# A change to a kernel

A Trainium2 kernel in Tile. Each change is traced through the code before it is run; then its result is given, and at the end why.

## The inputs

From the reference program:

~~~python
kernel_name = 'mk_decoder_preln_d2_seqx_r4_f7aed9'
~~~

The reference program's inputs, by name, type and shape:

~~~text
x: float32 [64, 128, 256]
ctx_1024: float32 [64, 128, 256]
mask_BxS2_fk1: float32 [64, 128]
L0_attn_wq: float32 [256, 256]
L0_attn_wk: float32 [256, 256]
L0_attn_wv: float32 [256, 256]
L0_attn_wo: float32 [256, 256]
L0_attn_bo: float32 [256]
L0_attn_cw1: float32 [16, 32, 1]
L0_attn_cb1: float32 [16, 32]
L0_attn_cw2: float32 [16, 32, 32]
L0_attn_cb2: float32 [16, 32]
L0_attn_cw3: float32 [16, 1, 32]
L0_attn_cb3: float32 [16, 1]
L0_xattn_Wp: float32 [256, 256]
L0_xattn_bp: float32 [256]
L0_ffn_slot_init: float32 [64, 256]
L0_ffn_slot_scale: float32 [64, 1]
L0_ffn_w1: float32 [128, 512]
L0_ffn_b1: float32 [128]
L0_ffn_w2: float32 [64, 128]
L0_ffn_b2: float32 [64]
L0_ffn_gru_wih: float32 [768, 256]
L0_ffn_gru_whh: float32 [768, 256]
L0_ffn_gru_bih: float32 [768]
L0_ffn_gru_bhh: float32 [768]
L0_ffn_wv: float32 [256, 256]
L0_ffn_bv: float32 [256]
L0_ffn_wo: float32 [256, 256]
L0_ffn_bo: float32 [256]
L0_ffn_tau: float32 [1]
L1_attn_Wqkv: float32 [256, 768]
L1_attn_bqkv: float32 [768]
L1_attn_Wproj: float32 [256, 256]
L1_attn_bproj: float32 [256]
L1_attn_w1: float32 [1, 32]
L1_attn_b1: float32 [32]
L1_attn_w2: float32 [32, 16]
L1_attn_b2: float32 [16]
L1_attn_c_param: float32 []
L1_attn_L_multiplier: float32 []
L1_xattn_Wq: float32 [256, 256]
L1_xattn_bq: float32 [256]
L1_xattn_Wk: float32 [256, 256]
L1_xattn_bk: float32 [256]
L1_xattn_Wv: float32 [256, 256]
L1_xattn_bv: float32 [256]
L1_xattn_Wo: float32 [256, 256]
L1_xattn_bo: float32 [256]
L1_ffn_w1: float32 [1024, 256]
L1_ffn_conv_w: float32 [1024, 1, 3]
L1_ffn_conv_b: float32 [1024]
L1_ffn_w2: float32 [256, 1024]
~~~

## The kernel

This version passes the check below. Parts that the changes do not touch are left out, as marked.

~~~python
from contextlib import ExitStack
import numpy as np
import concourse.bacc as bacc
import concourse.bass as bass
import concourse.tile as tile
from concourse import bass_utils, mybir
from concourse.masks import make_identity
F = mybir.dt.float32
BF = mybir.dt.bfloat16
AF = mybir.ActivationFunctionType
ALU = mybir.AluOpType
AX = mybir.AxisListType
D = 256
H = 16
DH = 16
S = 128
WIN = 7
SLOTS = 64
GB = 4
HID = 1024
MAGIC = 12582912.0
NEG = -1.0e30
CONV_PE = (0, 1, 3, 4, 6)
class Ctx:
    pass
def shift_windows(tile_ap, b, c):
    base = tile_ap[:, c, b, 0:S]
    return bass.AP(base.tensor, base.offset, [list(base.ap[0]), [1, WIN], [1, S]])
def shift_windows2(tile_ap, b, th):
    base = tile_ap[:, 0, b, 64 * th : 64 * th + 64]
    return bass.AP(
        base.tensor, base.offset,
        [list(base.ap[0]), [GB * (S + 6), 2], [1, 64], [1, WIN]],
    )
def setup(k):
    nc, a = k.nc, k.a
    res = k.res
    k.x = []
    for g in range(k.G):
        xt = res.tile([S, GB, D], F, name=f"x{g}")
        k.x.append(xt)
        src = a["x"][g * GB : (g + 1) * GB].rearrange("b l d -> l b d")
        if g == 0:
            nc.sync.dma_start(out=xt, in_=src)
    k.ident = res.tile([128, 128], F, name="ident")
    make_identity(nc, k.ident)
    k.identb = res.tile([128, 128], BF, name="identb")
    make_identity(nc, k.identb)
    k.ones = res.tile([128, 128], F, name="ones")
    nc.gpsimd.memset(k.ones, 1.0)
    k.expo = res.tile([128, GB], F, name="expo")
    nc.gpsimd.memset(k.expo, -0.5)
def load(k, pool, name, eng=None):
    ap = k.a[name]
    t = pool.tile(list(ap.shape), F, name="t_" + name)
    (eng or k.nc.sync).dma_start(out=t, in_=ap)
    return t
def load_row(k, pool, name, parts=128):
    ap = k.a[name]
    t = pool.tile([parts, ap.shape[0]], F, name="t_" + name)
    k.nc.gpsimd.dma_start(out=t, in_=ap.partition_broadcast(parts))
    return t
def psum(k):
    return k.ps.tile([128, 512], F, tag="ps", name="ps")
def psum2(k):
    return k.sc.tile([128, 2, 512], F, tag="sc", name="sc")
def ln_stats(k, pool, g):
    nc = k.nc
    st = pool.tile([S, GB, 6], F, tag="ln_st", name="ln_st")
    mv = pool.tile([S, GB, 2], F, tag="ln_mv", name="ln_mv")
    ve = pool.tile([S, GB], F, tag="ln_ve", name="ln_ve")
    rs = pool.tile([S, GB], F, tag="ln_rs", name="ln_rs")
    for b in range(GB):
        nc.vector.bn_stats(st[:, b, :], k.x[g][:, b, :])
        nc.vector.bn_aggr(mv[:, b, :], st[:, b, :])
    nc.vector.tensor_scalar(ve, mv[:, :, 1], 1e-5, None, ALU.add)
    nc.gpsimd.tensor_tensor(rs, ve, k.expo, ALU.pow)
    return mv, rs
def layernorm(k, pool, g, out):
    mv, rs = ln_stats(k, pool, g)
    for b in range(GB):
        k.nc.vector.tensor_scalar(
            out[:, b, 0:D], k.x[g][:, b, :], mv[:, b, 0:1], rs[:, b : b + 1],
            ALU.subtract, ALU.mult,
        )
def transpose_group(k, src, dst):
    nc = k.nc
    for kc in range(2):
        p = psum(k)
        for b in range(GB):
            nc.tensor.transpose(
                p[:, b * S : (b + 1) * S], src[:, b, kc * 128 : (kc + 1) * 128], k.ident
            )
        if kc == 0:
            nc.scalar.copy(dst[:, kc, :], p)
        else:
            nc.vector.tensor_copy(dst[:, kc, :], p)
def project(k, out, w, c0, cn, rhsT, n0, n):
    for kc in range(2):
        k.nc.tensor.matmul(
            out, w[:, kc, c0 : c0 + cn], rhsT[:, kc, n0 : n0 + n],
            start=(kc == 0), stop=(kc == 1),
        )
def out_project(k, out, aT, w):
    for kc in range(2):
        k.nc.tensor.matmul(out, aT[:, kc, :], w[:, kc, :], start=(kc == 0), stop=(kc == 1))
def prep_window(k, pool):
    nc, a = k.nc, k.a
    w = Ctx()
    w.wq = load(k, pool, "a_wq")
    w.wk = load(k, pool, "a_wk")
    w.wv = load(k, pool, "a_wv")
    w.wo = load(k, pool, "a_wo")
    w.bo = load_row(k, pool, "a_bo")
    w.gather = pool.tile([128, GB, GB, 8], F, name="gather")
# ... lines 116 to 120 left out
    w.spread = pool.tile([128, GB, 128], F, name="spread")
    for b in range(GB):
        four = pool.tile([128, 4, GB * 8], F, name="four", tag="four", bufs=1)
# ... lines 124 to 129 left out
    w.conn = pool.tile([128, WIN], F, name="conn")
    n = WIN * H
    with k.tc.tile_pool(name="connw", bufs=1) as cp:
# ... lines 133 to 139 left out
        h1 = cp.tile([n, 32], F, name="h1")
        nc.vector.scalar_tensor_tensor(h1, cw1, pos[:, 0:1], cb1, ALU.mult, ALU.add)
        nc.scalar.activation(h1, h1, AF.Gelu)
        pr = cp.tile([n, 32, 32], F, name="pr")
# ... lines 144 to 147 left out
        h2 = cp.tile([n, 32], F, name="h2")
# ... lines 149 to 152 left out
        cw = cp.tile([n, 1], F, name="cw")
        nc.vector.tensor_reduce(cw, h2, AX.X, ALU.add)
        nc.vector.tensor_tensor(cw, cw, cb3, ALU.add)
        dg = cp.tile([128, n], F, name="dg")
# ... lines 157 to 160 left out
        e = cp.tile([S, WIN, H], F, name="ce")
        pv = p[:, 0:n].rearrange("p (w h) -> p w h", h=H)
        m = cp.tile([S, H], F, name="cm")
# ... lines 164 to 166 left out
        sm = cp.tile([S, H], F, name="csm")
# ... lines 168 to 172 left out
        mine = cp.tile([128, H], F, name="mine")
# ... lines 174 to 179 left out
def window_project(k, w, g, wp, w1, kt, vt):
# ... lines 181 to 186 left out
    xn = w1.tile([S, GB, D], F, tag="xn", name="xn")
    layernorm(k, wp, g, xn)
    nc.gpsimd.tensor_tensor(
        k.x[g], k.x[g], w.bo.unsqueeze(1).to_broadcast([S, GB, D]), ALU.add
    )
    xnT = w1.tile([128, 2, GB * S], F, tag="xnT", name="xnT")
    transpose_group(k, xn, xnT)
    qt = wp.tile([128, 2, GB, S], F, tag="qt", name="qt")
    for c in range(2):
        p = psum(k)
        project(k, p, w.wq, c * 128, 128, xnT, 0, GB * S)
        nc.scalar.activation(
            qt[:, c], p.rearrange("p (b l) -> p b l", l=S), AF.Copy, scale=0.25
        )
        p = psum(k)
        project(k, p, w.wk, c * 128, 128, xnT, 0, GB * S)
        nc.scalar.copy(kt[:, c, :, 3 : 3 + S], p.rearrange("p (b l) -> p b l", l=S))
        p = psum(k)
        project(k, p, w.wv, c * 128, 128, xnT, 0, GB * S)
        nc.scalar.copy(vt[:, c, :, 3 : 3 + S], p.rearrange("p (b l) -> p b l", l=S))
    t = Ctx()
    t.g, t.qt, t.kt, t.vt = g, qt, kt, vt
    t.scp = k.s1.tile([128, 512], F, tag="s1", name="s1")
    return t
def window_products(k, t, b, wp):
    pr = wp.tile([128, 2, WIN, S], F, tag="pr", name="pr")
    for c in range(2):
        k.nc.gpsimd.tensor_tensor(
            pr[:, c], shift_windows(t.kt, b, c),
            t.qt[:, c, b, :].unsqueeze(1).to_broadcast([128, WIN, S]), ALU.mult,
        )
    return pr
def window_scores(k, w, t, b, pr):
    for th in range(2):
        for c in range(2):
            q = 2 * th + c
            k.nc.tensor.matmul(
                t.scp[32 * q : 32 * q + 32, 0 : WIN * 64],
                w.gather[:, b].rearrange("p b h -> p (b h)"),
                pr[:, c, :, 64 * th : 64 * th + 64],
                start=(b == 0), stop=(b == GB - 1),
            )
def window_softmax(k, w, t, wp, w1):
    nc = k.nc
    sv = t.scp[:, 0 : WIN * 64].rearrange("p (w l) -> p l w", l=64)
    def over(x):
        return x.unsqueeze(2).to_broadcast([128, 64, WIN])
    m = wp.tile([128, 64], F, tag="m", name="m")
    nc.vector.tensor_reduce(m, sv, AX.X, ALU.max)
    e = wp.tile([128, 64, WIN], F, tag="e", name="e")
    nc.vector.tensor_tensor(e, sv, over(m), ALU.subtract)
    nc.scalar.activation(e, e, AF.Exp)
    ec = wp.tile([128, 64, WIN], F, tag="ec", name="ec")
    nc.vector.tensor_tensor(ec, e, w.conn.unsqueeze(1).to_broadcast([128, 64, WIN]), ALU.mult)
    se = wp.tile([128, 64], F, tag="se", name="se")
    sc = wp.tile([128, 64], F, tag="scn", name="scn")
    nc.vector.tensor_reduce(se, e, AX.X, ALU.add)
    nc.vector.tensor_reduce(sc, ec, AX.X, ALU.add)
    nc.vector.scalar_tensor_tensor(se, se, 1e-9, sc, ALU.mult, ALU.add)
    nc.vector.reciprocal(se, se)
    t.fw = wp.tile([128, 64, WIN], F, tag="fw", name="fw")
    nc.vector.tensor_tensor(t.fw, ec, over(se), ALU.mult)
def window_values(k, w, t, b, wp):
    nc = k.nc
    oT = wp.tile([128, 2, S], F, tag="oT", name="oT")
    bc = [psum2(k) for _ in range(2)]
    for th in range(2):
        for c in range(2):
# ... lines 255 to 259 left out
    for th in range(2):
        pv = wp.tile([128, 2, 64, WIN], F, tag="pv", name="pv")
# ... lines 262 to 269 left out
def window_out(k, w, t, b, oT):
    xb = k.x[t.g][:, b, :]
    py = psum(k)
    out_project(k, py[:, 0:D], oT, w.wo)
    k.nc.vector.tensor_tensor(xb, py[:, 0:D], xb, ALU.add)
def stage_window(k, w):
    nc = k.nc
    with k.tc.tile_pool(name="wa", bufs=2) as wp, k.tc.tile_pool(name="wa1", bufs=1) as w1:
        pads = []
        for i in range(4):
            pad = w1.tile([128, 2, GB, S + 6], F, name=f"pad{i}")
            nc.gpsimd.memset(pad, 0.0)
            pads.append(pad)
        prev = None
        for g in range(k.G + 1):
            t = None
            if g < k.G:
                i = 2 * (g % 2)
                t = window_project(k, w, g, wp, w1, pads[i], pads[i + 1])
            if prev is not None:
                window_softmax(k, w, prev, wp, w1)
            last = None
            for b in range(GB):
                if t is not None:
                    pr = window_products(k, t, b, wp)
                if prev is not None:
                    oT = window_values(k, w, prev, b, wp)
                if t is not None:
                    window_scores(k, w, t, b, pr)
                if prev is not None:
                    if last is not None:
                        window_out(k, w, prev, b - 1, last)
                    last = oT
            if prev is not None:
                window_out(k, w, prev, GB - 1, last)
            prev = t
class Batch:
    pass
class Heads:
    def __init__(self, paired):
        self.paired = paired
        self.step = S + 16 if paired else S
        self.base = [(self.step * c + 16 if c % 2 else self.step * c) if paired else S * c for c in range(4)]
        self.size = self.base[3] + S + 16
    def head(self, c, r):
        return 8 * (c // 2) + 2 * r + c % 2 if self.paired else 4 * c + r
    def extra(self, nm, r0):
        base = nm[:, 0:1]
        return bass.AP(base.tensor, base.offset + 16 + 32 * r0, [list(base.ap[0]), [32, 2], [self.step, 4]])
def score_burst(k, first, second):
    t = k.sc.tile([128, 4, 512], F, tag="sc", name="sc")
    for c in range(4):
        for rr in range(2):
            for side, job in enumerate((first, second)):
                if job is None:
                    continue
                b, hf = job
                r = hf * 2 + rr
                rows = slice(32 * r, 32 * r + 32)
                st, mv = (b.qt, b.kt) if side == 0 else (b.kt, b.q2)
                k.nc.tensor.matmul(
                    t[:, side * 2 + rr, c * S : (c + 1) * S], st[rows, c, :], mv[rows, c, :],
# ... lines 332 to 334 left out
def score_max(k, pool, t, job, bias_s):
    nc = k.nc
    b, hf = job
    src = t[:, 0:2, :]
    if bias_s is not None:
        sb = pool.tile([S, 2, 512], F, tag="sb", name="sb")
        nc.vector.tensor_tensor(sb, src, bias_s[:, hf * 2 : hf * 2 + 2, :], ALU.add)
        src = sb
    nc.vector.tensor_reduce(
        b.lay.extra(b.nm, hf * 2),
        src.rearrange("p r (c m) -> p r c m", m=S), AX.X, ALU.max, negate=True,
    )
def score_exp(k, pool, w1, t, job, bias_t):
    nc = k.nc
    b, hf = job
    src = t[:, 2:4, :]
    e = (w1 if hf else pool).tile([S, 2, 512], F, tag=f"e{hf}", name=f"e{hf}")
    if bias_t is not None:
        nc.vector.tensor_tensor(e, src, bias_t[:, hf * 2 : hf * 2 + 2, :], ALU.add)
        src = e
    nc.scalar.activation(e, src, AF.Exp)
    b.e[hf] = e
def shift_query(k, pool, b):
    nc = k.nc
    pt = psum(k)
    for c in range(4):
        nc.tensor.transpose(
            pt[:, c * S : (c + 1) * S], b.nm[:, b.lay.base[c] : b.lay.base[c] + S], k.ident
        )
    b.q2 = pool.tile([128, 4, S], F, tag="q2", name="q2")
    nc.vector.tensor_tensor(b.q2, pt.rearrange("p (c l) -> p c l", l=S), b.qt, ALU.add)
def weigh_values(k, pool, b):
    nc = k.nc
    av = psum(k)
    for c in range(4):
        for r in range(4):
            nc.tensor.matmul(
                av[32 * r : 32 * r + 32, c * S : (c + 1) * S], b.va[:, b.lay.head(c, r), :],
                b.e[r // 2][:, r % 2, c * S : (c + 1) * S], start=True, stop=True,
            )
    b.avs = pool.tile([128, 4, S], F, tag="avs", name="avs")
    nc.scalar.copy(b.avs, av.rearrange("p (c l) -> p c l", l=S))
def divide(k, pool, b):
# ... lines 378 to 380 left out
        nc.tensor.transpose(tv[:, c * S : (c + 1) * S], b.avs[:, c, :], k.ident)
    avv = tv.rearrange("p (h i) -> p h i", i=32)
    rec = pool.tile([S, H], F, tag="rec", name="rec")
    nc.vector.reciprocal(rec, avv[:, :, 16])
    if b.row_scale is not None:
        nc.vector.tensor_scalar(rec, rec, b.row_scale, None, ALU.mult)
    b.ao = pool.tile([S, H, DH], F, tag="ao", name="ao")
    nc.vector.tensor_tensor(
        b.ao, avv[:, :, 0:16], rec.unsqueeze(2).to_broadcast([S, H, DH]), ALU.mult
    )
def turn_output(k, pool, b):
    nc = k.nc
    p = psum(k)
    aof = b.ao.rearrange("p h d -> p (h d)")
    for kc in range(2):
        nc.tensor.transpose(p[:, kc * S : (kc + 1) * S], aof[:, kc * 128 : (kc + 1) * 128], k.ident)
    b.aT = pool.tile([128, 2, S], F, tag="aT", name="aT")
    nc.scalar.copy(b.aT, p[:, 0 : 2 * S].rearrange("p (c l) -> p c l", l=S))
def finish_batch(k, b, wo):
    py = psum(k)
    out_project(k, py[:, 0:D], b.aT, wo)
    b.fin(py[:, 0:D])
def attention_stage(k, pool, w1, prep, wo, lay, bias_s=None, bias_t=None):
    nms = []
    for i in range(2):
        t = w1.tile([S, lay.size], F, name=f"negmax{i}")
        k.nc.gpsimd.memset(t, 0.0)
        nms.append(t)
    bs = {}
    def start(n):
        b = bs[n] = prep(n)
        b.lay = lay
        b.nm = nms[n % 2]
        b.e = [None, None]
    def at(j, lag):
        n, odd = divmod(j - lag, 2)
        return bs.get(n) if not odd else None
    start(0)
    for j in range(2 * k.NB + 9):
        n, hf = divmod(j, 2)
        first = (bs[n], hf) if n < k.NB else None
        m, mf = divmod(j - 3, 2)
        second = (bs[m], mf) if 0 <= m < k.NB else None
        if first or second:
            t = score_burst(k, first, second)
            if first:
                score_max(k, w1, t, first, bias_s)
            if second:
                score_exp(k, pool, w1, t, second, bias_t)
        if at(j, 5):
            weigh_values(k, pool, at(j, 5))
        if at(j, 6):
            divide(k, pool, at(j, 6))
        if at(j, 7):
            turn_output(k, pool, at(j, 7))
        if at(j, 8):
            finish_batch(k, bs.pop((j - 8) // 2), wo)
        if hf == 0 and n + 1 < k.NB:
            start(n + 1)
        if hf == 1 and n < k.NB:
            shift_query(k, pool, bs[n])
def load_group(k, pool, g):
    cx = pool.tile([S, GB, D], F, tag="cx", name="cx")
    k.nc.sync.dma_start(
        out=cx, in_=k.a["ctx"][g * GB : (g + 1) * GB].rearrange("b l d -> l b d")
    )
    return cx
def stage_cross0(k, w):
    nc = k.nc
    with k.tc.tile_pool(name="wb", bufs=2) as wp, k.tc.tile_pool(name="wb1", bufs=1) as w1, \
            k.tc.tile_pool(name="wb3", bufs=3) as w3:
        qps, kps, vas = [], [], []
        for i in range(2):
            qp = w1.tile([S, H, 32], F, name=f"qp{i}")
            nc.gpsimd.memset(qp, 0.0)
            nc.gpsimd.memset(qp[:, :, 17:18], 1.0)
            qps.append(qp)
            kp = w1.tile([S, H, 32], F, name=f"kp{i}")
            nc.gpsimd.memset(kp, 0.0)
            nc.gpsimd.memset(kp[:, :, 16:17], 1.0)
            kps.append(kp)
        for i in range(4):
            va = w1.tile([S, H, 32], F, name=f"va{i}")
            nc.gpsimd.memset(va, 0.0)
            nc.gpsimd.memset(va[:, :, 16:17], 1.0)
            vas.append(va)
        cxs = {0: load_group(k, wp, 0)}
        stats = {}
        def prep(bi):
            g, b = divmod(bi, GB)
            if b == 0:
                if g + 1 < k.G:
                    cxs[g + 1] = load_group(k, wp, g + 1)
                mv, rs = ln_stats(k, wp, g)
                r4 = wp.tile([S, GB], F, tag="r4", name="r4")
# ... lines 476 to 479 left out
            qp, kp, va = qps[b % 2], kps[b % 2], vas[b]
            xb = k.x[g][:, b, :]
            nc.vector.tensor_scalar(
                qp[:, :, 0:DH], xb.rearrange("p (h d) -> p h d", d=DH),
                mv[:, b, 0:1], r4[:, b : b + 1], ALU.subtract, ALU.mult,
            )
            xm = wp.tile([S, D], F, tag="xm", name="xm")
            nc.gpsimd.tensor_scalar(xm, w.bp, mk, None, ALU.mult)
            nc.gpsimd.tensor_tensor(xb, xb, xm, ALU.add)
            cv = cxs[g][:, b, :].rearrange("p (h d) -> p h d", d=DH)
            nc.gpsimd.tensor_copy(kp[:, :, 0:DH], cv)
            nc.gpsimd.tensor_copy(kp[:, :, 17], w.mbias[:, bi : bi + 1].to_broadcast([S, H]))
            nc.gpsimd.tensor_scalar(va[:, :, 0:DH], cv, mk, None, ALU.mult)
            t = Batch()
            t.qt = w3.tile([128, 4, S], F, tag="qt", name="qt")
            t.kt = w3.tile([128, 4, S], F, tag="kt", name="kt")
            for src, dst in ((qp, t.qt), (kp, t.kt)):
                p = psum(k)
                sf = src.rearrange("p h i -> p (h i)")
                for c in range(4):
                    nc.tensor.transpose(
                        p[:, c * S : (c + 1) * S], sf[:, c * 128 : (c + 1) * 128], k.ident
                    )
                nc.scalar.copy(dst, p.rearrange("p (c l) -> p c l", l=S))
            t.va, t.row_scale = va, mk
            def fin(y):
                nc.vector.scalar_tensor_tensor(xb, y, mk, xb, ALU.mult, ALU.add)
            t.fin = fin
            return t
        attention_stage(k, wp, w1, prep, w.wp, Heads(False))
def prep_cross0(k, pool):
    nc = k.nc
    w = Ctx()
    w.wp = load(k, pool, "b_wp")
    w.bp = load_row(k, pool, "b_bp")
    w.mask = load(k, pool, "mask")
    w.mbias = pool.tile([S, k.NB], F, name="mbias")
    nc.vector.tensor_scalar(w.mbias, w.mask, 0.0, -1.0e9, ALU.is_equal, ALU.mult)
    return w
def prep_slots(k, pool):
    nc = k.nc
    w = Ctx()
    w.w1 = pool.tile([128, 2, 128], F, name="c_w1x")
    nc.sync.dma_start(out=w.w1, in_=k.a["c_w1"][:, 0:2, :])
    w.w2 = load(k, pool, "c_w2")
    w.wih = load(k, pool, "c_wih")
    w.b2 = load_row(k, pool, "c_b2")
    w.bo = load_row(k, pool, "c_bo")
    w.c1 = pool.tile([128, 1], F, name="c_c1")
    w.itau = pool.tile([128, 1], F, name="c_itau")
    w.wvo = pool.tile([128, 2, D], F, name="c_wvo")
    w.bvo = pool.tile([128, D], F, name="c_bvo")
    w.crz = pool.tile([128, 2 * D], F, name="c_crz")
    w.ghn = pool.tile([128, D], F, name="c_ghn")
    w.bin = pool.tile([128, D], F, name="c_bin")
    w.hs = pool.tile([128, D], F, name="c_hs")
    with k.tc.tile_pool(name="slotw", bufs=1) as cp:
        tau = load_row(k, cp, "c_tau")
        ta = cp.tile([128, 1], F, name="ta")
# ... lines 539 to 541 left out
        w1s = cp.tile([128, 2, 128], F, name="w1s")
# ... lines 543 to 547 left out
        wv = load(k, cp, "c_wv")
        wo = load(k, cp, "c_wo")
        bv = load(k, cp, "c_bv")
        bih = load_row(k, cp, "c_bih")
        bhh = load_row(k, cp, "c_bhh")
        nc.vector.tensor_scalar(w.hs, si, ss[:, 0:1], None, ALU.mult)
        hsT = cp.tile([128, 2, 128], F, name="hsT")
# ... lines 555 to 560 left out
        sm = cp.tile([128, 2], F, name="smean")
        nc.vector.tensor_reduce(sm, hsT[:, :, 0:SLOTS], AX.X, ALU.add)
        nc.vector.tensor_scalar(sm, sm, 1.0 / SLOTS, None, ALU.mult)
        p = psum(k)
        for kc in range(2):
# ... lines 566 to 571 left out
        nc.vector.tensor_tensor(w.crz, p, bih[:, 0 : 2 * D], ALU.add)
        nc.vector.tensor_tensor(w.crz, w.crz, bhh[:, 0 : 2 * D], ALU.add)
        p = psum(k)
        out_project(k, p[:, 0:D], hsT, whh[:, :, 2 * D : 3 * D])
        nc.vector.tensor_tensor(w.ghn, p[:, 0:D], bhh[:, 2 * D : 3 * D], ALU.add)
        nc.vector.tensor_scalar(w.ghn, w.ghn, 0.5, None, ALU.mult)
        nc.vector.tensor_copy(w.bin, bih[:, 2 * D : 3 * D])
        for i in range(2):
            p = psum(k)
            for kc in range(2):
                nc.tensor.matmul(
                    p[:, 0:D], wv[:, kc, i * 128 : (i + 1) * 128], wo[:, kc, :],
                    start=(kc == 0), stop=(kc == 1),
                )
            nc.scalar.copy(w.wvo[:, i, :], p[:, 0:D])
        bvb = cp.tile([128, 2, 128], F, name="bvb")
        for kc in range(2):
            nc.vector.tensor_scalar(bvb[:, kc, :], k.ones, bv[:, kc : kc + 1], None, ALU.mult)
        p = psum(k)
        out_project(k, p[:, 0:D], bvb, wo)
        nc.scalar.copy(w.bvo, p[:, 0:D])
    return w
def slots_route(k, w, g, wp):
    nc = k.nc
    xn = wp.tile([S, GB, D + 1], F, tag="xn", name="xn")
    nc.gpsimd.memset(xn[:, :, D : D + 1], 1.0)
    layernorm(k, wp, g, xn)
    nc.gpsimd.tensor_tensor(
        k.x[g], k.x[g], w.bo.unsqueeze(1).to_broadcast([S, GB, D]), ALU.add
    )
    xnT = wp.tile([128, 2, GB * S], F, tag="xnT", name="xnT")
    transpose_group(k, xn, xnT)
    p = psum(k)
    project(k, p, w.w1, 0, 128, xnT, 0, GB * S)
    hT = wp.tile([128, GB * S], F, tag="hT", name="hT")
    nc.scalar.activation(hT, p, AF.Gelu, bias=w.c1[:, 0:1])
    p = psum(k)
    for b in range(GB):
        nc.tensor.matmul(
            p[:, b * SLOTS : (b + 1) * SLOTS], hT[:, b * S : (b + 1) * S], w.w2,
            start=True, stop=True,
        )
    lg = wp.tile([S, GB, SLOTS], F, tag="lg", name="lg")
    nc.vector.tensor_tensor(
        lg, p[:, 0 : GB * SLOTS].rearrange("p (b s) -> p b s", s=SLOTS),
        w.b2.unsqueeze(1).to_broadcast([S, GB, SLOTS]), ALU.add,
    )
    nc.vector.tensor_scalar(lg, lg, w.itau[:, 0:1], None, ALU.mult)
    m8 = wp.tile([S, GB, 8], F, tag="m8", name="m8")
    al = wp.tile([S, GB, SLOTS], F, tag="al", name="al")
    e = wp.tile([S, GB, SLOTS], F, tag="e", name="e")
    for b in range(GB):
        nc.vector.max(m8[:, b], lg[:, b])
        nc.vector.match_replace(al[:, b], m8[:, b], lg[:, b], -3.0e38)
    nc.vector.tensor_tensor(al, al, lg, ALU.not_equal)
    nc.vector.tensor_tensor(
        e, lg, m8[:, :, 0:1].to_broadcast([S, GB, SLOTS]), ALU.subtract
    )
    nc.scalar.activation(e, e, AF.Exp)
    nc.vector.tensor_tensor(al, al, e, ALU.mult)
    den = wp.tile([S, GB], F, tag="den", name="den")
    nc.vector.tensor_reduce(den, al, AX.X, ALU.add)
    nc.vector.reciprocal(den, den)
    nc.vector.tensor_tensor(
        al, al, den.unsqueeze(2).to_broadcast([S, GB, SLOTS]), ALU.mult
    )
    return xn, al
def slots_update(k, w, g, xn, al, pb, wp):
    nc = k.nc
    p = psum(k)
    for j in range(2):
        b = pb * 2 + j
        nc.tensor.matmul(
            p[64 * j : 64 * j + 64, 0 : D + 1], al[:, b, :], xn[:, b, :],
            start=True, stop=True,
        )
    yield
    ws = wp.tile([128, 1], F, tag="ws", name="ws")
    nc.vector.tensor_scalar(ws, p[:, D : D + 1], 1e-8, None, ALU.add)
    nc.vector.reciprocal(ws, ws)
    gi = wp.tile([128, D], F, tag="gi", name="gi")
    nc.scalar.activation(gi, p[:, 0:D], AF.Copy, scale=ws[:, 0:1])
    yield
    p = psum(k)
    for kc in range(2):
# ... lines 657 to 659 left out
    nc.tensor.transpose(
        p[:, 256:384], al[:, pb * 2 : pb * 2 + 2, :].rearrange("p b s -> p (b s)"),
        k.ident,
    )
    giT = wp.tile([128, 3, 128], F, tag="giT", name="giT")
    nc.scalar.copy(giT, p[:, 0:384].rearrange("p (c l) -> p c l", l=128))
    prz = psum(k)
    out_project(k, prz, giT, w.wih[:, :, 0 : 2 * D])
    pn = psum(k)
    out_project(k, pn[:, 0:D], giT, w.wih[:, :, 2 * D : 3 * D])
    rz = wp.tile([128, 2 * D], F, tag="rz", name="rz")
    nc.vector.tensor_tensor(rz, prz, w.crz, ALU.add)
    nc.scalar.activation(rz, rz, AF.Tanh, scale=0.5)
    yield
    nn = wp.tile([128, D], F, tag="nn", name="nn")
    rg = wp.tile([128, D], F, tag="rg", name="rg")
    nc.vector.tensor_tensor(nn, pn[:, 0:D], w.bin, ALU.add)
    nc.vector.scalar_tensor_tensor(rg, rz[:, 0:D], 1.0, w.ghn, ALU.add, ALU.mult)
    nc.gpsimd.tensor_tensor(nn, nn, rg, ALU.add)
    nc.scalar.activation(nn, nn, AF.Tanh)
    nc.gpsimd.tensor_tensor(rg, w.hs, nn, ALU.subtract)
    nc.vector.scalar_tensor_tensor(
        rg, rz[:, D : 2 * D], 1.0, rg, ALU.add, ALU.mult
    )
    nc.vector.scalar_tensor_tensor(nn, rg, 0.5, nn, ALU.mult, ALU.add)
    yield
    p = psum(k)
    for kc in range(2):
        nc.tensor.transpose(
            p[:, kc * 128 : (kc + 1) * 128], nn[:, kc * 128 : (kc + 1) * 128], k.ident
        )
    sT = wp.tile([128, 2, 128], F, tag="sT", name="sT")
    nc.scalar.copy(sT, p[:, 0:256].rearrange("p (c l) -> p c l", l=128))
    p = psum(k)
    out_project(k, p[:, 0:D], sT, w.wvo)
    sv = wp.tile([128, D], F, tag="sv", name="sv")
    nc.vector.tensor_tensor(sv, p[:, 0:D], w.bvo, ALU.add)
    yield
    po = psum2(k)
    for j in range(2):
        nc.tensor.matmul(
            po[:, j, 0:D], giT[64 * j : 64 * j + 64, 2, :], sv[64 * j : 64 * j + 64, :],
            start=True, stop=True,
        )
    xs = k.x[g][:, pb * 2 : pb * 2 + 2, :]
    nc.vector.tensor_tensor(xs, po[:, :, 0:D], xs, ALU.add)
def stage_slots(k, w):
    with k.tc.tile_pool(name="wc", bufs=2) as wp, k.tc.tile_pool(name="wc4", bufs=4) as wq:
        prev = None
        for g in range(k.G + 1):
            cur = slots_route(k, w, g, wp) if g < k.G else None
            if prev is not None:
                parts = [slots_update(k, w, g - 1, *prev, pb, wq) for pb in range(GB // 2)]
                while parts:
                    parts = [q for q in parts if next(q, q) is not q]
            prev = cur
def prep_proj(k, pool, s):
    w = Ctx()
    w.wq = load(k, pool, s + "_wq")
    w.wk = load(k, pool, s + "_wk")
    w.wv = load(k, pool, s + "_wv")
    w.wo = load(k, pool, s + "_wo")
    bq = load(k, pool, s + "_bq")
    bk = load(k, pool, s + "_bk")
    w.par = pool.tile([128, 2], F, name=s + "_par")
    w.parq = pool.tile([128, 2], F, name=s + "_parq")
    w.bq = pool.tile([128, 2, 2], F, name=s + "_bqs")
    w.bk = pool.tile([128, 2, 2], F, name=s + "_bks")
    iv = k.ident.rearrange("p (r par i) -> p par r i", par=2, i=DH)
    k.nc.vector.tensor_reduce(w.par, iv, AX.XY, ALU.add)
    k.nc.vector.tensor_scalar(w.parq, w.par, 0.25, None, ALU.mult)
    one = k.ident.rearrange("p (r par i) -> p par r i", par=2, i=DH)[:, :, :, 0]
    for par in range(2):
        o = pool.tile([128, 1], F, name=f"{s}_one{par}")
        k.nc.vector.tensor_reduce(o, one[:, 1 - par], AX.X, ALU.add)
        k.nc.vector.tensor_scalar(w.bq[:, :, par], bq, w.parq[:, par : par + 1], None, ALU.mult)
        k.nc.vector.tensor_scalar(
            w.bk[:, :, par], bk, w.par[:, par : par + 1], o[:, 0:1], ALU.mult, ALU.add
        )
    w.bv = load_row(k, pool, s + "_bv")
    w.bo = load_row(k, pool, s + "_bo")
    return w
def prep_fire(k, pool):
    nc = k.nc
    bt = pool.tile([S, 4, 4, S], F, name="bias_t")
    bs = pool.tile([S, 4, 4, S], F, name="bias_s")
    with k.tc.tile_pool(name="firew", bufs=1) as cp:
        w1 = load(k, cp, "f_w1")
# ... lines 748 to 752 left out
        thr = cp.tile([128, 1], F, name="thr")
        nc.scalar.activation(thr, lm, AF.Abs, scale=512.0)
        pn = cp.tile([128, 32], F, name="pn")
        nd = cp.tile([128, 32, S], F, name="nd")
# ... lines 757 to 776 left out
        for hq in range(2):
            p = psum2(k)
            for t in range(32):
                for qq in range(2):
# ... lines 781 to 801 left out
def stage_attn(k, w, cross, bias=None):
    nc = k.nc
    pre = "we" if cross else "wd"
    bias_t, bias_s = bias if bias is not None else (None, None)
    with k.tc.tile_pool(name=pre, bufs=2) as wp, k.tc.tile_pool(name=pre + "1", bufs=1) as w1:
        vas = []
        for i in range(2):
            va = w1.tile([S, GB, H, 32], F, name=f"{pre}va{i}")
# ... lines 810 to 813 left out
        def group_project(g):
            xn = w1.tile([S, GB, D], F, tag="xn", name="xn")
            cx = load_group(k, w1, g) if cross else None
            layernorm(k, wp, g, xn)
            nc.gpsimd.tensor_tensor(
                k.x[g], k.x[g], w.bo.unsqueeze(1).to_broadcast([S, GB, D]), ALU.add
            )
            yield
            xnT = w1.tile([128, 2, GB * S], F, tag="xnT", name="xnT")
            transpose_group(k, xn, xnT)
            if cross:
                kvT = w1.tile([128, 2, GB * S], F, tag="kvT", name="kvT")
                transpose_group(k, cx, kvT)
            else:
                kvT = xnT
            yield
            qt = wp.tile([128, 4, GB * S], F, tag="qt", name="qt")
            kt = wp.tile([128, 4, GB * S], F, tag="kt", name="kt")
            for dst, wt, src, sc, bi in (
                (qt, w.wq, xnT, w.parq, w.bq), (kt, w.wk, kvT, w.par, w.bk)
            ):
                for cc in range(2):
                    p = psum(k)
                    project(k, p, wt, cc * 128, 128, src, 0, GB * S)
                    for par in range(2):
                        nc.scalar.activation(
                            dst[:, 2 * cc + par], p, AF.Identity,
                            scale=sc[:, par : par + 1], bias=bi[:, cc, par : par + 1],
                        )
                    yield
            va = vas[g % 2]
            for b2 in range(2):
# ... lines 846 to 859 left out
                if b2 == 0:
                    yield
            proj[g] = qt, kt, va
        def advance(g, parts):
            for _ in range(parts):
                if g in pending and next(pending[g], pending) is pending:
                    del pending[g]
        def prep(bi):
            g, b = divmod(bi, GB)
            if bi == 0:
# ... lines 870 to 878 left out
            t.va, t.row_scale = va[:, b], None
            xb = k.x[g][:, b, :]
            t.fin = lambda y: nc.vector.tensor_tensor(xb, y, xb, ALU.add)
            return t
        attention_stage(k, wp, w1, prep, w.wo, Heads(True), bias_s, bias_t)
def quant_weight(k, cp, src, wq, n):
    nc = k.nc
    ra = cp.tile([128, 1], F, tag="ra", name="ra")
    nc.vector.tensor_reduce(ra, src, AX.X, ALU.add, apply_absolute_value=True)
    rb = cp.tile([128, 128], F, tag="rb", name="rb")
# ... lines 889 to 891 left out
    ws = k.fw.tile([128, 1], F, name=f"ws{n}")
    nc.vector.tensor_scalar(ws, p[:, 0:1], 1.0 / (HID * D), 1e-5, ALU.mult, ALU.max)
    iw = cp.tile([128, 1], F, tag="iw", name="iw")
    nc.vector.reciprocal(iw, ws)
    nc.vector.tensor_scalar(src, src, iw[:, 0:1], MAGIC, ALU.mult, ALU.add)
    nc.vector.tensor_scalar(src, src, MAGIC, None, ALU.subtract)
    nc.vector.tensor_scalar(wq, src, 1.0, -1.0, ALU.min, ALU.max)
    return ws
def prep_bitnet(k, pool):
    nc = k.nc
    w = Ctx()
    k.fw = pool
    w.w1 = pool.tile([128, 2, HID], BF, name="g_w1q")
    w.w2 = pool.tile([128, 8, D], BF, name="g_w2q")
    w.cw = pool.tile([128, 8, 3], F, name="g_cws")
    w.cb = load(k, pool, "g_cb")
    w.ws2 = pool.tile([128, 1], F, name="g_ws2")
    with k.tc.tile_pool(name="bitw", bufs=1) as cp:
        s1 = load(k, cp, "g_w1")
        s2 = load(k, cp, "g_w2")
        cw = load(k, cp, "g_cw")
        ws1 = quant_weight(k, cp, s1, w.w1.rearrange("p c n -> p (c n)"), 1)
        ws2 = quant_weight(k, cp, s2, w.w2.rearrange("p c n -> p (c n)"), 2)
        nc.vector.tensor_scalar(
            w.cw.rearrange("p j t -> p (j t)"), cw, ws1[:, 0:1], None, ALU.mult
        )
        nc.vector.tensor_scalar(w.ws2, ws2, 1.0 / 127.0, None, ALU.mult)
    return w
def tap_matrices(k, w, pool):
    w.taps = pool.tile([128, len(CONV_PE), 3, 128], F, name="taps")
    for i, j in enumerate(CONV_PE):
        for t in range(3):
            k.nc.gpsimd.tensor_scalar(
                w.taps[:, i, t, :], k.ident, w.cw[:, j, t : t + 1], None, ALU.mult
            )
def bcast_rows(k, wp, col, tag):
    nc = k.nc
    dg = wp.tile([128, GB, 128], F, tag=tag, name=tag)
    for b in range(GB):
        nc.gpsimd.tensor_scalar(dg[:, b], k.ident, col[:, b : b + 1], None, ALU.mult)
    p = psum(k)
    nc.tensor.matmul(p, k.ones, dg.rearrange("p b l -> p (b l)"), start=True, stop=True)
    return p
def bitnet_in(k, w, g, wp):
    nc = k.nc
    xn = wp.tile([S, GB, D], F, tag="xn", name="xn")
    layernorm(k, wp, g, xn)
    cl = wp.tile([S, GB], F, tag="cl", name="cl")
    nc.vector.tensor_reduce(cl, xn, AX.X, ALU.max, apply_absolute_value=True)
    nc.vector.tensor_scalar(cl, cl, 1e-5, None, ALU.max)
    sc = wp.tile([S, GB], F, tag="sc", name="scl")
    nc.vector.reciprocal(sc, cl)
    nc.vector.tensor_scalar(sc, sc, 127.0, None, ALU.mult)
    nc.vector.tensor_scalar(cl, cl, 1.0 / 127.0, None, ALU.mult)
    for b in range(GB):
        nc.vector.tensor_scalar(
            xn[:, b], xn[:, b], sc[:, b : b + 1], MAGIC, ALU.mult, ALU.add
        )
    nc.gpsimd.tensor_scalar(
        xn, xn, MAGIC + 127.0, MAGIC - 128.0, ALU.min, ALU.max
    )
    xq = wp.tile([S, GB, D], BF, tag="xq", name="xq")
    nc.vector.tensor_scalar(xq, xn, MAGIC, None, ALU.subtract)
    xqT = wp.tile([128, 2, GB * S], BF, tag="xqT", name="xqT")
    pb = k.ps.tile([128, 2, 512], BF, tag="ps", name="psb")
    for kc in range(2):
        for b in range(GB):
            nc.tensor.transpose(
                pb[:, kc, b * S : (b + 1) * S], xq[:, b, kc * 128 : (kc + 1) * 128],
                k.identb,
            )
    nc.scalar.copy(xqT, pb)
    p = bcast_rows(k, wp, cl, "dg")
    isb = wp.tile([128, GB, S], F, tag="isb", name="isb")
    nc.scalar.copy(isb, p.rearrange("p (b l) -> p b l", l=S))
    return xqT, isb
def bitnet_hidden(k, w, j, xqT, isb, hp):
    p = psum(k)
    project(k, p, w.w1, j * 128, 128, xqT, 0, GB * S)
    k.nc.vector.tensor_tensor(
        hp[:, :, 1 : S + 1], p.rearrange("p (b l) -> p b l", l=S), isb, ALU.mult
    )
def bitnet_conv(k, w, j, hs, hp):
    nc = k.nc
    if j in CONV_PE:
        pc = k.sc.tile([128, GB, S], F, tag="cv", name="cv")
# ... lines 978 to 998 left out
def bitnet_scale(k, w, hs, m4, wp):
    nc = k.nc
    nc.vector.tensor_tensor(m4[:, 0:2], m4[:, 0:2], m4[:, 2:4], ALU.max)
    mx = wp.tile([128, GB * S], F, tag="mx", name="mx")
# ... lines 1003 to 1008 left out
    c2 = wp.tile([S, GB], F, tag="c2", name="c2")
    nc.vector.tensor_reduce(
        c2, p.rearrange("p (b l) -> p b l", l=128), AX.X, ALU.max
    )
    nc.vector.tensor_scalar(c2, c2, 1e-5, None, ALU.max)
    s2 = wp.tile([S, GB], F, tag="s2", name="s2")
    nc.vector.reciprocal(s2, c2)
    nc.vector.tensor_scalar(s2, s2, 127.0, None, ALU.mult)
    nc.vector.tensor_scalar(c2, c2, w.ws2[:, 0:1], None, ALU.mult)
    p = bcast_rows(k, wp, s2, "dg")
    s2b = wp.tile([128, GB * S], F, tag="s2b", name="s2b")
    nc.scalar.copy(s2b, p)
    return c2, s2b
def bitnet_quant(k, j, hs, s2b, uq):
    nc = k.nc
    nc.gpsimd.tensor_tensor(hs[:, j], hs[:, j], s2b, ALU.mult)
    nc.vector.tensor_scalar(uq[:, j], hs[:, j], MAGIC, MAGIC, ALU.add, ALU.subtract)
def bitnet_out(k, w, g, uq, c2):
    nc = k.nc
    for b in range(GB):
# ... lines 1029 to 1034 left out
        nc.vector.scalar_tensor_tensor(
            k.x[g][:, b, :], p[:, 0:D], c2[:, b : b + 1], k.x[g][:, b, :],
            ALU.mult, ALU.add,
        )
# ... lines 1039 to 1041 left out
def stage_bitnet(k, w):
    nc = k.nc
    with k.tc.tile_pool(name="wf", bufs=2) as wp, k.tc.tile_pool(name="wf1", bufs=1) as w1:
        hps = []
        tap_matrices(k, w, w1)
        for i in range(4):
            hp = w1.tile([128, GB, S + 2], F, name=f"hp{i}")
            nc.gpsimd.memset(hp, 0.0)
            hps.append(hp)
        prev = None
        n = 0
        for g in range(k.G + 1):
            hs = None
            if g < k.G:
                xqT, isb = bitnet_in(k, w, g, wp)
                hs = wp.tile([128, 8, GB * S], F, tag="hs", name="hs")
                m4 = wp.tile([128, 4, GB * S], F, tag="m4", name="m4")
            if prev is not None:
                c2, s2b = bitnet_scale(k, w, *prev, wp)
                uq = w1.tile([128, 8, GB * S], BF, tag="uq", name="uq")
            for j in range(9):
                if hs is not None:
# ... lines 1064 to 1067 left out
                    if j % 2 == 0 and j > 0:
                        ab = w1.tile([128, 2, GB * S], F, tag="ab", name="ab", bufs=2)
                        nc.scalar.activation(ab, hs[:, j - 2 : j], AF.Abs)
                        nc.vector.tensor_tensor(
                            m4[:, j // 2 - 1], ab[:, 0], ab[:, 1], ALU.max
                        )
                if prev is not None and j < 8:
                    bitnet_quant(k, j, prev[0], s2b, uq)
            n += 8
            if prev is not None:
                bitnet_out(k, w, g - 1, uq, c2)
            prev = (hs, m4) if hs is not None else None
def decoder(tc, a, stages="ABCDEF"):
    k = Ctx()
    k.tc, k.nc, k.a = tc, tc.nc, a
    k.NB = a["x"].shape[0]
    k.G = k.NB // GB
    def scores(name, bufs):
        return tc.tile_pool(name=name, bufs=bufs, space=bass.MemoryType.PSUM)
    with ExitStack() as ctx:
        k.res = ctx.enter_context(tc.tile_pool(name="res", bufs=1))
        setup(k)
        with tc.tile_pool(name="w0", bufs=1) as w0:
            with scores("psP", 4) as k.ps:
                wa = prep_window(k, w0)
                wb = prep_cross0(k, w0)
                we = prep_proj(k, k.res, "e")
                wf = prep_bitnet(k, k.res)
                wc = prep_slots(k, w0)
            with scores("psA", 3) as k.ps, scores("s1A", 1) as k.s1, scores("scA", 2) as k.sc:
                stage_window(k, wa)
            k.ps = ctx.enter_context(scores("ps", 4))
            if "B" in stages:
                with scores("scB", 1) as k.sc:
                    stage_cross0(k, wb)
            if "C" in stages:
                with scores("scC", 2) as k.sc:
                    stage_slots(k, wc)
        with tc.tile_pool(name="w1", bufs=1) as w1:
            if "D" in stages:
                wd = prep_proj(k, w1, "d")
                with scores("scP", 2) as k.sc:
                    bt, bs = prep_fire(k, w1)
                with scores("scD", 1) as k.sc:
                    stage_attn(k, wd, False, (bt, bs))
        if "E" in stages:
            with scores("scE", 1) as k.sc:
                stage_attn(k, we, True)
        if "F" in stages:
            with scores("scF", 3) as k.sc:
                stage_bitnet(k, wf)
        else:
            for g in range(k.G):
                k.nc.sync.dma_start(
                    out=a["out"][g * GB : (g + 1) * GB].rearrange("b l d -> l b d"), in_=k.x[g]
                )
def _km(w):
    n = w.shape[0] // 128
    return np.ascontiguousarray(w.reshape(n, 128, -1).transpose(1, 0, 2))
PAIRED = [Heads(True).head(c, r) for c in range(4) for r in range(4)]
def _pair_rows(w):
    return np.ascontiguousarray(w.reshape(H, DH, -1)[PAIRED].reshape(w.shape))
def layouts(**i):
    i = {n: np.asarray(v) for n, v in i.items()}
    g = lambda p: {n[len(p) :]: v for n, v in i.items() if n.startswith(p)}
    A, B, C = g("L0_attn_"), g("L0_xattn_"), g("L0_ffn_")
    Dd, E, Ff = g("L1_attn_"), g("L1_xattn_"), g("L1_ffn_")
    rep = lambda v: np.ascontiguousarray(np.tile(v, (WIN, 1)))
    o = {
        "x": i["x"],
        "ctx": i["ctx_1024"],
        "mask": np.ascontiguousarray(i["mask_BxS2_fk1"].T),
        "a_wq": _km(A["wq"].T),
        "a_wk": _km(A["wk"].T),
        "a_wv": _km(A["wv"].T),
        "a_wo": _km(A["wo"].T),
        "a_bo": A["bo"],
        "a_cw1": rep(A["cw1"][:, :, 0]),
# ... lines 1146 to 1164 left out
        "c_bv": np.ascontiguousarray(C["bv"].reshape(2, 128).T),
        "c_wo": _km(C["wo"].T),
        "c_bo": C["bo"],
        "c_tau": C["tau"].reshape(1),
# ... lines 1169 to 1176 left out
        "f_w1": np.ascontiguousarray(np.tile(Dd["w1"].reshape(32, 1), (4, 1))),
        "f_b1": np.ascontiguousarray(np.tile(Dd["b1"].reshape(32, 1), (4, 1))),
        "f_w2": np.ascontiguousarray(np.tile(Dd["w2"][:, PAIRED], (4, 1))),
# ... lines 1180 to 1198 left out
_OUT = (64, 128, 256)
def kernel(**inputs):
    nc = bacc.Bacc("TRN2", target_bir_lowering=False, num_devices=1)
    arrays, aps = {}, {}
    for name, v in layouts(**inputs).items():
        v = np.ascontiguousarray(v)
        arrays[f"in_{name}_dram"] = v
        aps[name] = nc.dram_tensor(
            f"in_{name}_dram", v.shape, mybir.dt.from_np(v.dtype), kind="ExternalInput"
        ).ap()
    aps["out"] = nc.dram_tensor("out_0_dram", _OUT, F, kind="ExternalOutput").ap()
    with tile.TileContext(nc) as tc:
        decoder(tc, aps)
    r = bass_utils.run_bass_kernel_spmd(nc, [arrays], core_ids=[0])
    return r.results[0]["out_0_dram"]
~~~

## The check

Each version is built for the chip and then run in the instruction-level simulator with its race detector on. The run must end, and the outputs must be finite and agree with the reference within bounds. A version can fail by a data race, a semaphore race, a deadlock, NaN or inf, wrong values, a read of memory that it has not written, or a refusal by the build. The simulator fills memory that was never written with NaN and refuses most reads of bytes that still belong to an earlier tile. Tile gives a tile its slot at its first write; tiles of one tag take their slots in the order in which the code first writes them, while other ready work may be reordered; a deadlock over slots is found when the kernel is built. The race detector takes semaphore waits and drains, with what follows from them, as order. Queue order serves between TensorE's matmuls and transposes, except in the row-tile case below; on another engine it does not order a compute instruction's write after an earlier compute instruction's read, whatever the distance. It also counts as data races, when nothing orders them, two engines on one PSUM bank and 32-partition quadrant, reads included; two matmuls from different row tiles of one tiling mode into one bank and quadrant; and two Pool instructions in which different Q7 cores both read or both write the same 16 partitions, the cores being counted from each operand's start partition. A wait on an engine's compute instruction covers its earlier compute instructions. Most reads of SBUF or PSUM bytes last written under another tensor's name are refused, padding included.

## Change 1, to the kernel above

~~~diff
--- before.py
+++ after.py
@@ -400,7 +400,7 @@
     py = psum(k)
     out_project(k, py[:, 0:D], b.aT, wo)
     b.fin(py[:, 0:D])
-def attention_stage(k, pool, w1, prep, wo, lay, bias_s=None, bias_t=None):
+def attention_stage(k, pool, w1, prep, wo, lay, bias_s=None, bias_t=None, tick=None):
     nms = []
     for i in range(2):
         t = w1.tile([S, lay.size], F, name=f"negmax{i}")
@@ -439,16 +439,18 @@
             start(n + 1)
         if hf == 1 and n < k.NB:
             shift_query(k, pool, bs[n])
+        if tick is not None:
+            tick(j)
 def load_group(k, pool, g):
     cx = pool.tile([S, GB, D], F, tag="cx", name="cx")
     k.nc.sync.dma_start(
         out=cx, in_=k.a["ctx"][g * GB : (g + 1) * GB].rearrange("b l d -> l b d")
     )
     return cx
-def stage_cross0(k, w):
+def stage_cross0(k, w, wc):
     nc = k.nc
     with k.tc.tile_pool(name="wb", bufs=2) as wp, k.tc.tile_pool(name="wb1", bufs=1) as w1, \
-            k.tc.tile_pool(name="wb3", bufs=3) as w3:
+            k.tc.tile_pool(name="wb3", bufs=3) as w3, k.tc.tile_pool(name="wc2", bufs=2) as c2:
         qps, kps, vas = [], [], []
         for i in range(2):
             qp = w1.tile([S, H, 32], F, name=f"qp{i}")
@@ -506,7 +508,9 @@
                 nc.vector.scalar_tensor_tensor(xb, y, mk, xb, ALU.mult, ALU.add)
             t.fin = fin
             return t
-        attention_stage(k, wp, w1, prep, w.wp, Heads(False))
+        slots = Slots(k, wc, c2, w1)
+        attention_stage(k, wp, w1, prep, w.wp, Heads(False), tick=slots.tick)
+        slots.finish()
 def prep_cross0(k, pool):
     nc = k.nc
     w = Ctx()
@@ -591,43 +595,49 @@
         out_project(k, p[:, 0:D], bvb, wo)
         nc.scalar.copy(w.bvo, p[:, 0:D])
     return w
-def slots_route(k, w, g, wp):
-    nc = k.nc
-    xn = wp.tile([S, GB, D + 1], F, tag="xn", name="xn")
+def slots_route(k, w, g, wp, w1):
+    nc = k.nc
+    xn = wp.tile([S, GB, D + 1], F, tag="c_xn", name="c_xn")
     nc.gpsimd.memset(xn[:, :, D : D + 1], 1.0)
     layernorm(k, wp, g, xn)
     nc.gpsimd.tensor_tensor(
         k.x[g], k.x[g], w.bo.unsqueeze(1).to_broadcast([S, GB, D]), ALU.add
     )
-    xnT = wp.tile([128, 2, GB * S], F, tag="xnT", name="xnT")
+    yield
+    xnT = w1.tile([128, 2, GB * S], F, tag="c_xnT", name="c_xnT")
     transpose_group(k, xn, xnT)
+    yield
     p = psum(k)
     project(k, p, w.w1, 0, 128, xnT, 0, GB * S)
-    hT = wp.tile([128, GB * S], F, tag="hT", name="hT")
+    hT = w1.tile([128, GB * S], F, tag="hT", name="hT")
     nc.scalar.activation(hT, p, AF.Gelu, bias=w.c1[:, 0:1])
+    yield
     p = psum(k)
     for b in range(GB):
         nc.tensor.matmul(
             p[:, b * SLOTS : (b + 1) * SLOTS], hT[:, b * S : (b + 1) * S], w.w2,
             start=True, stop=True,
         )
-    lg = wp.tile([S, GB, SLOTS], F, tag="lg", name="lg")
+    lg = w1.tile([S, GB, SLOTS], F, tag="c_lg", name="c_lg")
     nc.vector.tensor_tensor(
         lg, p[:, 0 : GB * SLOTS].rearrange("p (b s) -> p b s", s=SLOTS),
         w.b2.unsqueeze(1).to_broadcast([S, GB, SLOTS]), ALU.add,
     )
     nc.vector.tensor_scalar(lg, lg, w.itau[:, 0:1], None, ALU.mult)
+    yield
     m8 = wp.tile([S, GB, 8], F, tag="m8", name="m8")
-    al = wp.tile([S, GB, SLOTS], F, tag="al", name="al")
-    e = wp.tile([S, GB, SLOTS], F, tag="e", name="e")
+    al = wp.tile([S, GB, SLOTS], F, tag="c_al", name="c_al")
+    e = w1.tile([S, GB, SLOTS], F, tag="c_e", name="c_e")
     for b in range(GB):
         nc.vector.max(m8[:, b], lg[:, b])
         nc.vector.match_replace(al[:, b], m8[:, b], lg[:, b], -3.0e38)
+    yield
     nc.vector.tensor_tensor(al, al, lg, ALU.not_equal)
     nc.vector.tensor_tensor(
         e, lg, m8[:, :, 0:1].to_broadcast([S, GB, SLOTS]), ALU.subtract
     )
     nc.scalar.activation(e, e, AF.Exp)
+    yield
     nc.vector.tensor_tensor(al, al, e, ALU.mult)
     den = wp.tile([S, GB], F, tag="den", name="den")
     nc.vector.tensor_reduce(den, al, AX.X, ALU.add)
@@ -695,24 +705,37 @@
     sv = wp.tile([128, D], F, tag="sv", name="sv")
     nc.vector.tensor_tensor(sv, p[:, 0:D], w.bvo, ALU.add)
     yield
-    po = psum2(k)
+    po = psum(k).rearrange("p (j d) -> p j d", d=D)
     for j in range(2):
         nc.tensor.matmul(
-            po[:, j, 0:D], giT[64 * j : 64 * j + 64, 2, :], sv[64 * j : 64 * j + 64, :],
+            po[:, j], giT[64 * j : 64 * j + 64, 2, :], sv[64 * j : 64 * j + 64, :],
             start=True, stop=True,
         )
     xs = k.x[g][:, pb * 2 : pb * 2 + 2, :]
-    nc.vector.tensor_tensor(xs, po[:, :, 0:D], xs, ALU.add)
-def stage_slots(k, w):
-    with k.tc.tile_pool(name="wc", bufs=2) as wp, k.tc.tile_pool(name="wc4", bufs=4) as wq:
-        prev = None
-        for g in range(k.G + 1):
-            cur = slots_route(k, w, g, wp) if g < k.G else None
-            if prev is not None:
-                parts = [slots_update(k, w, g - 1, *prev, pb, wq) for pb in range(GB // 2)]
-                while parts:
-                    parts = [q for q in parts if next(q, q) is not q]
-            prev = cur
+    nc.vector.tensor_tensor(xs, po, xs, ALU.add)
+class Slots:
+    def __init__(self, k, w, pool, w1):
+        self.k, self.w, self.pool, self.w1 = k, w, pool, w1
+        self.g = 0
+        self.routing, self.updating, self.routed = None, [], None
+    def tick(self, j):
+        k = self.k
+        if self.routing is None and self.g < k.G and j > 2 * (GB * self.g + GB - 1) + 8:
+            self.routing = slots_route(k, self.w, self.g, self.pool, self.w1)
+        self.updating = [q for q in self.updating if next(q, q) is not q]
+        if self.routing is not None:
+            try:
+                next(self.routing)
+            except StopIteration as stop:
+                self.updating = [
+                    slots_update(k, self.w, self.g, *stop.value, pb, self.pool)
+                    for pb in range(GB // 2)
+                ]
+                self.routing = None
+                self.g += 1
+    def finish(self):
+        while self.g < self.k.G or self.updating:
+            self.tick(1 << 30)
 def prep_proj(k, pool, s):
     w = Ctx()
     w.wq = load(k, pool, s + "_wq")
@@ -1089,20 +1112,18 @@
         setup(k)
         with tc.tile_pool(name="w0", bufs=1) as w0:
             with scores("psP", 4) as k.ps:
-                wa = prep_window(k, w0)
+                wf = prep_bitnet(k, k.res)
                 wb = prep_cross0(k, w0)
-                we = prep_proj(k, k.res, "e")
-                wf = prep_bitnet(k, k.res)
                 wc = prep_slots(k, w0)
-            with scores("psA", 3) as k.ps, scores("s1A", 1) as k.s1, scores("scA", 2) as k.sc:
-                stage_window(k, wa)
+            with tc.tile_pool(name="wA", bufs=1) as wA:
+                with scores("psQ", 4) as k.ps:
+                    wa = prep_window(k, wA)
+                with scores("psA", 3) as k.ps, scores("s1A", 1) as k.s1, scores("scA", 2) as k.sc:
+                    stage_window(k, wa)
             k.ps = ctx.enter_context(scores("ps", 4))
-            if "B" in stages:
-                with scores("scB", 1) as k.sc:
-                    stage_cross0(k, wb)
-            if "C" in stages:
-                with scores("scC", 2) as k.sc:
-                    stage_slots(k, wc)
+            with scores("scB", 1) as k.sc:
+                stage_cross0(k, wb, wc)
+        we = prep_proj(k, k.res, "e")
         with tc.tile_pool(name="w1", bufs=1) as w1:
             if "D" in stages:
                 wd = prep_proj(k, w1, "d")
~~~

### Trace

1. Hunks in order.
- `attention_stage` gains `tick=None`, called as `tick(j)` at the end of each trip.
- `stage_cross0(k, w, wc)` opens a pool `wc2` (bufs 2), builds `Slots(k, wc, c2, w1)`, passes `slots.tick` and calls `slots.finish()`.
- `slots_route` becomes a generator with six yields. `c_xn`, `m8`, `c_al`, `den` sit in `wc2`; `c_xnT`, `hT`, `c_lg`, `c_e` sit in `wb1` (bufs 1).
- `slots_update`: `po` changes from `psum2(k)` to `psum(k).rearrange("p (j d) -> p j d", d=D)`.
- `stage_slots` is replaced by the class `Slots`; the update tiles go from bufs 4 to bufs 2.
- `decoder`: `prep_window` moves to pool `wA` with PSUM pool `psQ`, `prep_bitnet` comes first, `we` is built after `w0` closes, and stages B and C merge under `scB`.

2. Tick timing. The condition is `j > 2 * (GB * self.g + GB - 1) + 8`. For g=0 it is j > 14. Batch 3 finishes through `at(j, 8)` at j = 14, so the route starts at j = 15, after the last `fin` on `k.x[0]` in code order. For g=1 it is j > 22, so j = 23. For g=15 it is j > 134, so j = 135; the loop ends at j = 2*64+8 = 136 and `finish` runs the rest. A route needs seven `next` calls (six yields and the return), and eight trips separate two groups, so group g's route ends at j = 21 and g+1 starts at 23. `stop.value` holds `xn, al`. The timing holds.

3. Could the slots work write `k.x[g]` while cross attention still reads it? `ln_stats(k, wp, g)` and the queries for group g precede `fin` of the same batches in code, and Tile derives the ordering of accesses to one tile. The next `prep` touches group g+1. Closed.

4. Bufs 2 in place of 4: two generators (pb = 0, 1) take `ws`, `gi`, `giT`, `rz`, `nn`, `rg`, `sT`, `sv` once each per group. Updates have six segments starting the trip after the route ends: j = 22 to 27 for g=0, and group 1's updates begin at j = 30. Two slots therefore suffice. In code order `c_xn` and `c_al` are last read by updates of g before the route of g+1 writes the second slot. Bufs 1 for `c_xnT`, `hT`, `c_lg`, `c_e`: each is consumed inside its own route. No cycle there.

5. Tag `ps`, four slots: across yields the updates hold at most two tiles (`p` in segment one, or `pn` after segment three). Attention tiles between them, such as `av`, `tv`, `p`, `py`, are read without needing any held tile. When part 1 writes `p`, `prz`, `pn`, part 0 holds one. The late readers of held tiles, such as `nc.vector.tensor_tensor(nn, pn[:, 0:D], w.bin, ALU.add)`, need only those tiles, `w.bin` and a free `nn` slot. No slot deadlock is seen.

6. PSUM banks: `ps` 4 plus `scB` one tile of [128, 4, 512] fp32, four banks, total 8. `psQ` 4 closes before `psA` 3, `s1A` 1 and `scA` 2×2, again 8. It fits. A `psum2` in `scB` would have shared the tag `sc`; the edit avoids that.

7. SBUF during cross attention, in bytes. `res`: 65536 + 1312 + about 8416 = 75264. `w0`: about 3584 (taking `b_wp` as [128, 2, 256]) + 16960 = 20544. `wb`: about 15648×2 = 31296. `wb1`: 32896. `wb3`: 12288. `wc2`: about 14240×2 = 28480. The sum is about 200768 against about 208 KiB. If `res` also reserves `we` for its whole life, 10496 more gives 211264, still under. Some lines of these stages are left out, so the total is not exact; the printed lines show no overflow.

8. Moved preparation: `prep_proj` uses `k.ident`, written in `setup`, and no PSUM, so building `we` after `w0` is safe; its first reader is stage E. `prep_bitnet` sets `k.fw = pool` before `quant_weight` uses it. `prep_window` under `psQ` sets `wa` before `stage_window`. Its internals are partly left out, but its operands come from inputs, `k.ident` and `k.ones`. Closed.

9. The `po` hunk. `psum(k)` is one [128, 512] fp32 tile, 2048 bytes per partition, exactly one bank. After the rearrange with d=256, `po[:, 0]` is bytes 0–1023 and `po[:, 1]` is bytes 1024–2047 of that bank. Before, `psum2` gave [128, 2, 512], so each j had its own bank. Are the two matmuls from different row tiles?
`po[:, j], giT[64 * j : 64 * j + 64, 2, :], sv[64 * j : 64 * j + 64, :]`
For j=0 the operands start at partition 0 with 64 rows; for j=1 they start at partition 64 with 64 rows. The row position follows from where the operands start, so these are row tiles 0 and 64 of one mode. The output is 128 partitions both times, so all four quadrants of the one bank are written by both.

10. Does anything order the pair? They are consecutive TensorE instructions to disjoint columns with no read between. The Trainium skill's PSUM page says different row tiles cannot access one bank at the same time, software must synchronise them, and such pairs raise the collision error. Queue order does not serve across row tiles of one tiling mode that write one bank and quadrant, and Tile adds only queue order between two TensorE instructions that write one tile. The `yield` before `po` lies ahead of both, not between them. So the pair is unordered, in every update of every group.

11. Neighbouring cases for contrast: in `slots_update`, `p[64 * j : 64 * j + 64, 0 : D + 1]` uses K = 128, so these are column tiles in different quadrants. `score_burst` sends each row group to its own bank (`side * 2 + rr`). Only `po` breaks this.

12. The values would be right otherwise: both matmuls use start and stop, and clearing bits loses no data where nothing accumulates. `po` and `xs` are both [128, 2, 256] in the final add.

13. Ranking: no build refusal or slot deadlock follows from the printed lines, and values and NaN appear clean. The row-tile collision at `po` is certain from the code, first met in group 0's update. The forecast is a data race on a PSUM bank.

Verdict before the run: it fails with a data race (chance of passing: 4 in 100).

### Result

The version failed with a data race.

~~~text
PsumBankConflict: PSUM bank conflict (core 0): PE WRITE(ps_4787) and the earlier PE WRITE(ps_4787) both use PSUM bank 3, partitions 0-31, and nothing orders them: the earlier instruction is PE instruction #1914 and engine PE is only synchronized with PE instructions through #1891. PSUM collision: two Tensor Engine matmuls from different row tiles (stationary operands at SBUF partitions 0 and 64, tiling mode 64x128) write the same PSUM bank quadrant (partitions 0-127 and 0-127) without ordering. The PE array runs different row tiles of one tiling mode concurrently; on trn2 this is NRT error 1004 (PSUM_COLLISION) at 4 or more fp32 columns per matmul and silently wrong sums at 1-2 columns.
Prior Instruction I-4788 :  PE Matmult out=[dt.float32@ps_4787_set:[[512, 128], [1, 256]]] in=[dt.float32@sv_4716_set:[[256, 64], [1, 256]], dt.float32@giT_4540_set+256:[[384, 64], [1, 128]]] start_tensor_calc=True stop_tensor_calc=True tile_size=(64, 128) tile_position=(0, 0) 
Current Instruction I-4789 :  PE Matmult out=[dt.float32@ps_4787_set+256:[[512, 128], [1, 256]]] in=[dt.float32@sv_4716_set+16384:[[256, 64], [1, 256]], dt.float32@giT_4540_set+24832:[[384, 64], [1, 128]]] start_tensor_calc=True stop_tensor_calc=True tile_size=(64, 128) tile_position=(64, 0)  update:S[PE_49]+=2
~~~

## Trying a fix

Step 9 found this. The message's PE #1914 (I-4788, row tile 0) and I-4789 (row tile 64) are the `j` matmuls of `po`, sharing `ps_4787` in PSUM bank 3; PE synchronization reaches only #1891, as step 10 expects. Each row tile needs its own PSUM tile.

~~~diff
--- before.py
+++ after.py
@@ -706,12 +706,12 @@
     nc.vector.tensor_tensor(sv, p[:, 0:D], w.bvo, ALU.add)
     yield
-    po = psum(k).rearrange("p (j d) -> p j d", d=D)
     for j in range(2):
+        po = psum(k)
         nc.tensor.matmul(
-            po[:, j], giT[64 * j : 64 * j + 64, 2, :], sv[64 * j : 64 * j + 64, :],
+            po[:, 0:D], giT[64 * j : 64 * j + 64, 2, :], sv[64 * j : 64 * j + 64, :],
             start=True, stop=True,
         )
-    xs = k.x[g][:, pb * 2 : pb * 2 + 2, :]
-    nc.vector.tensor_tensor(xs, po, xs, ALU.add)
+        xs = k.x[g][:, pb * 2 + j, :]
+        nc.vector.tensor_tensor(xs, po[:, 0:D], xs, ALU.add)
 class Slots:
     def __init__(self, k, w, pool, w1):
~~~

Two live `ps` tiles never share a bank, and reuse of a slot waits for its matmul and its add. Each part now takes two one-bank tiles in its last segment, both consumed there, so the four slots of `ps` create no cycle. PSUM stays at eight banks and SBUF is unchanged. The values match the old final add. What remains is a second fault, in the interleaving of stages B and C, that the first one hid. Chance of passing: 88 in 100.

The patched version passed the check.

The patched version passed, in the simulator and not on a chip: the reported conflict is gone, and no second fault showed behind it. The patch cures the fault by giving each row tile its own bank, with no added wait between the two matmuls. The try says that each row tile needs its own PSUM tile; that is one remedy, and a real ordering between the two matmuls would satisfy the rule as well. It gives up the single final add, now one per `j`, and each part takes two `ps` tiles there in place of one. The printed lines show no other place to mend.

## Why change 1 failed

Matmuls whose operands start at different partitions in this way are different row tiles, and queue order does not serve across row tiles of one tiling mode; two of them may write one bank and quadrant only with an ordering between them. The rule comes from the PE array, which runs row tiles concurrently.

In the passing kernel `po = psum2(k)` with `po[:, j, 0:D]` gave each `j` its own 2 KiB bank, so no ordering was needed.

A chip would be harmed: the Trainium skill's PSUM page measures the collision error at 4 or more fp32 columns, and these matmuls write 256.

The trace in hindsight. The forecast was right, and steps 9 and 10 decided it.

Step 3 is off by one group where it says "The next `prep` touches group g+1": when group 0's route starts at j = 15, batch 8 is already prepared and the next `prep` is for batch 9, in group 2. The step's conclusion stands, since that is still not group g.

Step 5's count of at most two held tiles stands: `rz` reads `prz` before the third `yield`, so each update carries only one PSUM tile across a yield, `p` or `pn`, and two updates run in step. The patched version adds a tile to each part's last segment, but carries none out of it.

Step 7 leans on left-out lines, as it says itself; the build reaching the simulator settles that space sufficed. The pass of the patched version settles the doubts about slots, tick timing and moved preparation in the simulator.

To carry over. When a change packs outputs that had separate PSUM banks into one tile, compare the start partitions of the stationary and moving operands of one matmul with those of the next: if the two matmuls start at different partitions in this way, they are different row tiles, and two of them in one tiling mode writing one bank and quadrant need an ordering that queue order does not give.
